# A change to a kernel

A Trainium2 kernel in raw Bass. Each change is traced through the code before it is run; then its result is given, and at the end why.

## The kernel

This version passes the check below. Parts that the changes do not touch are left out, as marked.

~~~python
from contextlib import ExitStack
import concourse.bass as bass
# ... lines 3 to 8 stand in the diff
P = 128
G = 4
NH = 16
DH = 16
HC = P // DH
KC = 2
# ... lines 15 to 20 stand in the diff
        self.handle, self.per, self.credit, self.step = handle, per, credit, step
    def at(self, i, k):
        return i * (self.per * self.step) + (k + self.credit) * self.step
def gated_xattn_moe(nc, x, ctx_in, mask, g_xattn, g_ffn, Wq, bq, Wkv, bkv, Wp, bp, Wg, bg, W1, b1, W2, b2, out):
    NB, S, D = x.shape
# ... lines 26 to 37 stand in the diff
            for sig in signals:
                eng.sem_inc(sig.handle, sig.credit * sig.step)
        wq = sb("wq", [P, KC, D])
        wkv = sb("wkv", [P, KC, 2 * D])
        wp = sb("wp", [P, KC, D])
        wg = sb("wg", [P, KC, E])
        w1 = sb("w1", [P, E, KC, H])
        w2 = sb("w2", [P, E, HK, D])
        b1c = sb("b1c", [P, E, HK])
        bqk = sb("bqk", [P, 2, KC])
        bv_row = sb("bv_row", [P, D])
        bp_row = sb("bp_row", [P, D])
        bg_row = sb("bg_row", [P, E])
        b2_e = sb("b2_e", [E, D])
        gate_in = sb("gate_in", [P, 2])
        gate_tanh = sb("gate_tanh", [P, 2])
        tbp_row = sb("tbp_row", [P, D])
        ident = sb("ident", [P, P])
        head_mask = sb("head_mask", [P, HC])
        bq4 = sb("bq4", [P, KC])
        half = sb("half", [P, G])
        expert_no = sb("expert_no", [P, E])
# ... lines 60 to 66 left out
        xn = sb("xn", [P, G, D])
        xb = sb("xb", [P, G, D])
        xT = sb("xT", [P, KC, G * P])
        cT = sb("cT", [P, KC, G * P])
        qT = sb("qT", [P, KC, G * P])
        kT = sb("kT", [P, KC, G * P])
        v = sb("v", [P, G, D])
        vbd = sb("vbd", [P, 2, NH, P])
        kbd = sb("kbd", [P, 2, HC, P])
# ... lines 76 to 80 left out
        rzT = sb("rzT", [P, KC, P])
        aT = sb("aT", [P, KC, P])
        x1 = sb("x1", [P, G, D])
        stat2 = sb("stat2", [P, G, 6])
# ... lines 85 to 91 stand in the diff
        prob = sb("prob", [P, G, E])
        top = sb("top", [P, G, 8])
        topi = sb("topi", [P, G, 8], U32)
        topf = sb("topf", [P, G, 2])
# ... lines 96 to 104 stand in the diff
        psW = ps("psW", [P, 512])
        bank = [psS[:, j // 2, 4 * (j % 2):4 * (j % 2) + 4, :].rearrange("p h k -> p (h k)") for j in range(4)]
        w_ld = signal("w_ld")
# ... lines 108 to 111 left out
        x_ld = signal("x_ld", step=16)
        c_ld = signal("c_ld", step=16)
        m_ld = signal("m_ld", step=16)
        mv_rdy = signal("mv_rdy")
        rstd_rdy = signal("rstd_rdy", 1)
        xn_rdy = signal("xn_rdy", 1, credit=1)
        xb_rdy = signal("xb_rdy", 1, credit=1)
        st1 = signal("st1", 10, credit=1)
        ev1 = signal("ev1", 8)
        v_rdy = signal("v_rdy", 2)
        kbd_rdy = signal("kbd_rdy", UNITS)
        vbd_rdy = signal("vbd_rdy", UNITS, credit=1)
        s_rdy = signal("s_rdy", UNITS, credit=2)
        sm_rdy = signal("sm_rdy", UNITS, credit=1)
        mx_rdy = signal("mx_rdy", UNITS)
        p_rdy = signal("p_rdy", UNITS, credit=2)
        rz_rdy = signal("rz_rdy", UNITS, credit=2)
        pt_rdy = signal("pt_rdy", 2 * UNITS, credit=5)
        ptd = signal("ptd", UNITS, credit=1)
        pta = signal("pta", UNITS, credit=1)
        pv_rdy = signal("pv_rdy", UNITS, credit=4)
        r_rdy = signal("r_rdy", G, credit=1)
        r_ev = signal("r_ev", G)
        a_rdy = signal("a_rdy", G, credit=1)
        proj_rdy = signal("proj_rdy", G, credit=1)
        x1_rdy = signal("x1_rdy", G, credit=1)
# ... lines 138 to 140 left out
        t2_rdy = signal("t2_rdy", KC)
        t2_ev = signal("t2_ev", KC)
        lg_rdy = signal("lg_rdy")
        lm_rdy = signal("lm_rdy")
        ex_rdy = signal("ex_rdy")
        gate_rdy = signal("gate_rdy")
        gt_rdy = signal("gt_rdy")
# ... lines 148 to 164 stand in the diff
            w = ap.shape[-1]
            assert (n - 1) * step + m <= w
            return bass.AP(ap.tensor, ap.offset, [ap.ap[0], [step, n], [1, m]])
        N_W = 17
        def pass_gate(eng):
            eng.sem_inc(passed.handle, 1)
        @block.sync
        def _(sp):
            loads = [
# ... lines 174 to 178 left out
                (bqk[:, 1, :], bkv[0:D].rearrange("(c p) -> p c", p=P)),
                (bv_row[:], bkv[D:2 * D].rearrange("(a n) -> a n", a=1).to_broadcast([P, D])),
                (bp_row[:], bp.rearrange("(a n) -> a n", a=1).to_broadcast([P, D])),
                (bg_row[:], bg.rearrange("(a n) -> a n", a=1).to_broadcast([P, E])),
                (b2_e[:], b2),
                (gate_in[:, 0:1], g_xattn.rearrange("(a n) -> a n", a=1).to_broadcast([P, 1])),
                (gate_in[:, 1:2], g_ffn.rearrange("(a n) -> a n", a=1).to_broadcast([P, 1])),
                (b1c[:], b1.rearrange("e (c p) -> p e c", p=P)),
                (w1[:, 0:E // 2], W1[0:E // 2].rearrange("e (c p) n -> p e c n", p=P)),
                (w2[:, 0:E // 2], W2[0:E // 2].rearrange("e (c p) n -> p e c n", p=P)),
                (w1[:, E // 2:], W1[E // 2:].rearrange("e (c p) n -> p e c n", p=P)),
                (w2[:, E // 2:], W2[E // 2:].rearrange("e (c p) n -> p e c n", p=P)),
            ]
            assert len(loads) == N_W
            with nc.allow_non_contiguous_dma(reason="bias columns, once"):
                for dst, src in loads:
                    sp.dma_start(dst, src).then_inc(w_ld.handle, 16)
            with sp.Fori(0, NG) as i:
                sp.wait_ge(xb_rdy.handle, xb_rdy.at(i, 0))
                sp.wait_ge(xn_rdy.handle, xn_rdy.at(i, 0))
                sp.dma_start(xg[:], xr[i]).then_inc(x_ld.handle, 16)
                sp.wait_ge(st1.handle, st1.at(i, 0))
# ... lines 201 to 215 stand in the diff
            pool.affine_select(out=head_mask[:], in_=head_mask[:], compare_op=ALU.is_ge, fill=0.0, base=0,
                               pattern=[[-DH, HC]], channel_multiplier=1).then_inc(const.handle, 1)
            pool.wait_ge(const.handle, 7)
# ... lines 219 to 225 stand in the diff
            pool.wait_ge(const.handle, 9)
            with pool.Fori(0, NG) as i:
                pool.wait_ge(mv_rdy.handle, mv_rdy.at(i, 1))
                pass_gate(pool)
                pool.tensor_scalar(var_eps[:], mv[:, :, 1], LN_EPS, None, ALU.add).then_inc(pool_step.handle, 1)
                pool.wait_ge(pool_step.handle, pool_step.at(i, 1))
                pool.tensor_tensor(rstd[:], var_eps[:], half[:], ALU.pow).then_inc(rstd_rdy.handle, 1)
                pool.wait_ge(x1_rdy.handle, x1_rdy.at(i, 0))
                pool.tensor_tensor(xb[:], xg[:], tbp_row[:].unsqueeze(1).to_broadcast([P, G, D]), ALU.add).then_inc(xb_rdy.handle, 1)
                for u in range(UNITS):
                    b, c = u // KC, u % KC
                    if u == 0:
                        pool.wait_ge(ev1.handle, ev1.at(i, 8))
                    pool.wait_ge(s_rdy.handle, s_rdy.at(i, u - 1))
                    pool.tensor_tensor(kbd[:, u % 2], kT[:, c, b * P:(b + 1) * P].unsqueeze(1).to_broadcast([P, HC, P]),
                                       head_mask[:].unsqueeze(2).to_broadcast([P, HC, P]), ALU.mult).then_inc(kbd_rdy.handle, 1)
                    if u == 0:
                        pool.wait_ge(v_rdy.handle, v_rdy.at(i, 2))
                    pool.wait_ge(pv_rdy.handle, pv_rdy.at(i, u - 3))
                    pass_gate(pool)
                    dst = vbd[:, b % 2, c * HC:(c + 1) * HC, :].rearrange("p h k -> p (h k)")
                    pool.tensor_copy(strided(dst, HC, P + DH, DH), v[:, b, c * P:(c + 1) * P].rearrange("p (h d) -> p h d", h=HC)
                                     ).then_inc(vbd_rdy.handle, 1)
# ... lines 249 to 260 stand in the diff
            act.activation(gate_tanh[:], gate_in[:], ACT.Tanh).then_inc(tanh_rdy.handle, 1)
            act.activation(bq4[:], bqk[:, 0, :], ACT.Copy, scale=0.25).then_inc(act_step.handle, 1)
            act.wait_ge(act_step.handle, 1)
            give_credit(act, p_rdy, h_act, pta)
            with act.Fori(0, NG) as i:
                for j in range(8):
                    act.wait_ge(st1.handle, st1.at(i, j + 1))
                    c = j % 2
                    if j < 4:
                        dst = (xT, cT)[j // 2]
                        act.activation(dst[:, c], bank[j % 4], ACT.Copy).then_inc(ev1.handle, 1)
                    elif j < 6:
                        act.activation(qT[:, c], bank[j % 4], ACT.Identity, bias=bq4[:, c:c + 1], scale=0.25).then_inc(ev1.handle, 1)
                    else:
                        act.activation(kT[:, c], bank[j % 4], ACT.Identity, bias=bqk[:, 1, c:c + 1]).then_inc(ev1.handle, 1)
                def second_half(u):
                    act.wait_ge(pt_rdy.handle, pt_rdy.at(i, 2 * u + 2))
                    act.wait_ge(pv_rdy.handle, pv_rdy.at(i, u - 1))
                    act.activation(pT[:, u % 2, 1], psP[:, 1], ACT.Copy).then_inc(pta.handle, 1)
                    if u % 2 == 1:
                        b = u // 2
                        act.wait_ge(r_rdy.handle, r_rdy.at(i, b + 1))
                        act.wait_ge(a_rdy.handle, a_rdy.at(i, b))
                        act.activation(rzT[:].rearrange("p c k -> p (c k)"), psA[:, 2:4].rearrange("p c k -> p (c k)"),
                                       ACT.Copy).then_inc(r_ev.handle, 1)
                for u in range(UNITS):
                    act.wait_ge(mx_rdy.handle, mx_rdy.at(i, u + 1))
                    act.wait_ge(rz_rdy.handle, rz_rdy.at(i, u - 1))
                    for h in range(HC):
                        ins = act.activation(s[:, u % 3, h], s[:, u % 3, h], ACT.Exp, bias=nmax[:, u % 2, h:h + 1],
# ... lines 291 to 294 left out
                second_half(UNITS - 1)
                for c in range(KC):
                    act.wait_ge(t2_rdy.handle, t2_rdy.at(i, c + 1))
                    act.activation(x2T[:, c], bank[c], ACT.Copy).then_inc(t2_ev.handle, 1)
                act.wait_ge(lm_rdy.handle, lm_rdy.at(i, 1))
# ... lines 300 to 317 stand in the diff
                ins.then_inc(dve_step.handle, 1)
                dve.wait_ge(dve_step.handle, i * DVE_STEPS + steps[0])
                if alone:
                    pass_gate(dve)
            def mark(ins):
                steps[0] += 1
                ins.then_inc(dve_step.handle, 1)
            def fence(i):
                dve.wait_ge(dve_step.handle, i * DVE_STEPS + steps[0])
# ... lines 327 to 332 stand in the diff
                    ins = dve.bn_stats(stat[:, b], xg[:, b])
                link(ins, i, alone=True)
                for b in range(G):
# ... lines 336 to 339 left out
                for b in range(G):
                    ins = dve.tensor_scalar(xn[:, b], xg[:, b], mv[:, b, 0:1], rstd[:, b:b + 1], ALU.subtract, ALU.mult)
                ins.then_inc(xn_rdy.handle, 1)
                for j in range(2):
                    dve.wait_ge(st1.handle, st1.at(i, 9 + j))
                    if j == 0:
                        dve.wait_ge(vbd_rdy.handle, vbd_rdy.at(i, 0))
                    dve.tensor_tensor(v[:, 2 * j:2 * j + 2], bank[j].rearrange("p (b n) -> p b n", b=2),
                                      bv_row[:].unsqueeze(1).to_broadcast([P, 2, D]), ALU.add).then_inc(v_rdy.handle, 1)
                dve.wait_ge(m_ld.handle, m_ld.at(i, 1))
                def row_max(u):
                    b = u // KC
                    dve.wait_ge(s_rdy.handle, s_rdy.at(i, u + 1))
                    dve.wait_ge(pt_rdy.handle, pt_rdy.at(i, 2 * u - 4))
                    dve.tensor_tensor(s[:, u % 3], psS[:, u % 2], mg[:, b].unsqueeze(1).to_broadcast([P, HC, P]),
                                      ALU.add).then_inc(sm_rdy.handle, 1)
                    dve.wait_ge(sm_rdy.handle, sm_rdy.at(i, u + 1))
                    dve.wait_ge(p_rdy.handle, p_rdy.at(i, u - 1))
                    dve.tensor_reduce(nmax[:, u % 2], s[:, u % 3], AX_X, ALU.max, negate=True).then_inc(mx_rdy.handle, 1)
                def residual(b):
# ... lines 360 to 365 stand in the diff
                    dve.wait_ge(p_rdy.handle, p_rdy.at(i, u + 1))
                    dve.wait_ge(r_rdy.handle, r_rdy.at(i, u // 2))
                    dve.reciprocal(rz[:, u % 2], z[:, u % 2].unsqueeze(2).to_broadcast([P, HC, DH])).then_inc(rz_rdy.handle, 1)
                    dve.wait_ge(pt_rdy.handle, pt_rdy.at(i, 2 * u + 1))
                    dve.wait_ge(pv_rdy.handle, pv_rdy.at(i, u - 1))
                    dve.tensor_copy(pT[:, u % 2, 0], psP[:, 0]).then_inc(ptd.handle, 1)
                def normalize(b):
                    dve.wait_ge(pv_rdy.handle, pv_rdy.at(i, 2 * b + 2))
                    dve.wait_ge(r_ev.handle, r_ev.at(i, b + 1))
                    dve.wait_ge(proj_rdy.handle, proj_rdy.at(i, b))
                    dve.tensor_tensor(aT[:], psA[:, 0:2], rzT[:], ALU.mult).then_inc(a_rdy.handle, 1)
                row_max(0)
                for u in range(UNITS):
                    if u + 1 < UNITS:
# ... lines 380 to 387 left out
                dve.wait_ge(x1_rdy.handle, x1_rdy.at(i, G))
                for b in range(G):
                    ins = dve.bn_stats(stat2[:, b], x1[:, b])
                link(ins, i, alone=True)
                for b in range(G):
                    ins = dve.bn_aggr(mv2[:, b], stat2[:, b])
                ins.then_inc(mv2_rdy.handle, 1)
                dve.wait_ge(mv2_rdy.handle, mv2_rdy.at(i, 1))
                dve.wait_ge(rstd2_rdy.handle, rstd2_rdy.at(i, 1))
# ... lines 397 to 402 stand in the diff
                link(dve.tensor_reduce(nlmax[:], logit[:], AX_X, ALU.max), i)
                dve.tensor_tensor(logit[:], logit[:], nlmax[:].unsqueeze(2).to_broadcast([P, G, E]), ALU.subtract
                                  ).then_inc(lm_rdy.handle, 1)
                dve.wait_ge(ex_rdy.handle, ex_rdy.at(i, 1))
                pass_gate(dve)
                for b in range(G):
                    link(dve.max(top[:, b], prob[:, b]), i, alone=True)
                    mark(dve.max_index(topi[:, b], top[:, b], prob[:, b]))
# ... lines 411 to 451 stand in the diff
                        pe.wait_ge(ev1.handle, ev1.at(i, j - 3))
                    elif j >= 8:
                        pe.wait_ge(ev1.handle, ev1.at(i, j - 3))
                    if j < 4:
                        if j == 0:
                            pe.wait_ge(xn_rdy.handle, xn_rdy.at(i, 1))
# ... lines 458 to 460 left out
                        for b in range(G):
                            ins = pe.transpose(bank[j][:, b * P:(b + 1) * P], src[:, b, c * P:(c + 1) * P], ident[:])
                    elif j < 8:
# ... lines 464 to 468 left out
                        for k in range(KC):
                            ins = pe.matmul(bank[j % 4], w[:, k, c * P:(c + 1) * P], src[:, k], start=(k == 0), stop=(k == KC - 1))
                    else:
                        for b in range(2 * (j - 8), 2 * (j - 8) + 2):
                            o = bank[j % 4][:, (b % 2) * D:(b % 2 + 1) * D]
                            for k in range(KC):
                                ins = pe.matmul(o, cT[:, k, b * P:(b + 1) * P], wkv[:, k, D:2 * D], start=(k == 0), stop=(k == KC - 1))
                    ins.then_inc(st1.handle, 1)
                def scores(u):
                    b, c = u // KC, u % KC
                    if u < 2:
                        pe.wait_ge(v_rdy.handle, v_rdy.at(i, 2))
                        pe.wait_ge(ev1.handle, ev1.at(i, 8))
                    if u >= 2:
                        pe.wait_ge(sm_rdy.handle, sm_rdy.at(i, u - 1))
                    pe.wait_ge(kbd_rdy.handle, kbd_rdy.at(i, u + 1))
                    for j in range(2):
                        ins = pe.matmul(psS[:, u % 2, 4 * j:4 * j + 4], qT[:, c, b * P:(b + 1) * P], kbd[:, u % 2, 4 * j:4 * j + 4],
                                        start=True, stop=True)
                    ins.then_inc(s_rdy.handle, 1)
                def probs_transposed(u):
                    pe.wait_ge(p_rdy.handle, p_rdy.at(i, u + 1))
                    for j in range(2):
                        pe.wait_ge((ptd, pta)[j].handle, (ptd, pta)[j].at(i, u))
                        for h in range(4):
                            ins = pe.transpose(psP[:, j, h * P:(h + 1) * P], s[:, u % 3, 4 * j + h], ident[:])
                        ins.then_inc(pt_rdy.handle, 1)
                def attention_out(u):
                    b, c = u // KC, u % KC
                    pe.wait_ge(vbd_rdy.handle, vbd_rdy.at(i, u + 1))
                    if c == 0:
                        pe.wait_ge(a_rdy.handle, a_rdy.at(i, b))
                    for j in range(2):
                        pe.wait_ge((ptd, pta)[j].handle, (ptd, pta)[j].at(i, u + 1))
                        for h in range(4):
                            hh = 4 * j + h
                            ins = pe.matmul(psA[:, c], vbd[:, b % 2, c * HC + hh], pT[:, u % 2, j, h * P:(h + 1) * P],
                                            start=(hh == 0), stop=(hh == HC - 1))
                    ins.then_inc(pv_rdy.handle, 1)
                    if c == 1:
                        pe.wait_ge(rz_rdy.handle, rz_rdy.at(i, u + 1))
                        for k in range(KC):
                            ins = pe.transpose(psA[:, 2 + k], rz[:, k].rearrange("p h d -> p (h d)"), ident[:])
                        ins.then_inc(r_rdy.handle, 1)
                def project(b):
                    pe.wait_ge(a_rdy.handle, a_rdy.at(i, b + 1))
                    pe.wait_ge(x1_rdy.handle, x1_rdy.at(i, b))
                    if b == 0:
                        pe.wait_ge(yb_ev.handle, yb_ev.at(i, 0))
# ... lines 518 to 529 stand in the diff
                project(G - 1)
                pe.wait_ge(xn2_rdy.handle, xn2_rdy.at(i, 1))
                for c in range(KC):
                    for b in range(G):
                        ins = pe.transpose(bank[c][:, b * P:(b + 1) * P], xn2[:, b, c * P:(c + 1) * P], ident[:])
                    ins.then_inc(t2_rdy.handle, 1)
                pe.wait_ge(t2_ev.handle, t2_ev.at(i, KC))
                for b in range(G):
# ... lines 538 to 577 stand in the diff
    import numpy as _np
    import concourse.bacc as _bacc
    from concourse import mybir as _mybir
    from concourse.bass_utils import run_bass_kernel_spmd as _run
    nc = _bacc.Bacc("TRN2", target_bir_lowering=False, num_devices=1)
    arrays, args = {}, []
    for name in _INS:
# ... lines 585 to 591 stand in the diff
~~~

## The check

Each version is built for the chip and then run in the instruction-level simulator with its race detector on. The run must end, and the outputs must be finite and agree with the reference within bounds. A version can fail by a data race, a semaphore race, a deadlock, NaN or inf, wrong values, a read of memory that it has not written, or a refusal by the build. The simulator fills memory that was never written with NaN and refuses most reads of bytes that still belong to an earlier tile.

## Change 1, to the kernel above

~~~diff
--- before.py
+++ after.py
@@ -3,6 +3,8 @@
 from concourse import mybir
 F32 = mybir.dt.float32
 U32 = mybir.dt.uint32
+I32 = mybir.dt.int32
+BF16 = mybir.dt.bfloat16
 ALU = mybir.AluOpType
 ACT = mybir.ActivationFunctionType
 AX_X = mybir.AxisListType.X
@@ -15,6 +17,9 @@
 LN_EPS = 1e-5
 TEMP = 5.0
 GATE_EPS = 1e-9
+T = 2
+TOP = 2
+RING = 4
 UNITS = G * KC
 class Signal:
     def __init__(self, handle, per, credit, step):
@@ -26,12 +31,23 @@
     E, _, H = W1.shape
     NG = NB // G
     HK = H // P
+    N = NB * S
+    TR = T * P
+    TILES = TOP * N // TR + E - 1
+    LISTED = TILES + 2
+    CAP = N + TR
+    W = D + E + 8
+    ID = D + E
+    DUMMY = E * CAP
+    x_rows = nc.dram_tensor("routed_rows", (E * CAP + TR, W), F32, kind="Internal").ap()
     assert S == P and D == KC * P and ctx_in.shape[1] == P and NH * DH == D
     with ExitStack() as stack:
         def sb(name, shape, dt=F32):
             return stack.enter_context(nc.sbuf_tensor(name, shape, dt))
         def ps(name, shape):
             return stack.enter_context(nc.psum_tensor(name, shape, F32))
+        def part(buf, size):
+            return buf.rearrange("p a b c -> p (a b c)")[:, 0:size]
         def signal(name, per=1, credit=0, step=1):
             return Signal(stack.enter_context(nc.semaphore(name)), per, credit, step)
         def give_credit(eng, *signals):
@@ -85,7 +101,6 @@
         mv2 = sb("mv2", [P, G, 2])
         var_eps2 = sb("var_eps2", [P, G])
         rstd2 = sb("rstd2", [P, G])
-        xn2 = sb("xn2", [P, G, D])
         x2T = sb("x2T", [P, KC, G * P])
         logit = sb("logit", [P, G, E])
         nlmax = sb("nlmax", [P, G])
@@ -96,9 +111,41 @@
         one1 = sb("one1", [P, G, E])
         one2 = sb("one2", [P, G, E])
         gsum = sb("gsum", [P, G])
-        gate = sb("gate", [P, G, E])
         gateT = sb("gateT", [E, G, P])
-        hT = sb("hT", [P, 2, HK, G * P])
+        rows = sb("rows", [P, G, W])
+        xn2 = rows[:, :, 0:D]
+        gate = rows[:, :, D:D + E]
+        pick = sb("pick", [P, G, E])
+        pick16 = sb("pick16", [P, G, E], BF16)
+        before16 = sb("before16", [P, P], BF16)
+        ones16 = sb("ones16", [P, P], BF16)
+        base = sb("base", [P, E])
+        slot = sb("slot", [P, G, E])
+        dest = sb("dest", [P, TOP, G])
+        dest_no = sb("dest_no", [P, TOP, G], U32)
+        token = sb("token", [P, G])
+        erow = sb("erow", [P, E])
+        MAXT = N // TR
+        tile_edge = sb("tile_edge", [1, MAXT])
+        over = sb("over", [1, E, MAXT])
+        n_tiles = sb("n_tiles", [1, E])
+        ends = sb("ends", [1, E])
+        tile_no = sb("tile_no", [1, LISTED])
+        past = sb("past", [1, LISTED, E])
+        past_n = sb("past_n", [1, LISTED, E])
+        t_exp = sb("t_exp", [1, LISTED])
+        t_row = sb("t_row", [1, LISTED])
+        pad_row = sb("pad_row", [1, E], I32)
+        tile_exp = sb("tile_exp", [1, LISTED], I32)
+        tile_row = sb("tile_row", [1, LISTED], I32)
+        pad_rows = sb("pad_rows", [P, T, W])
+        pad_id = sb("pad_id", [P, T])
+        xt = part(s[:], RING * T * W).rearrange("p (r a w) -> p r a w", r=RING, a=T)
+        xeT = sb("xeT", [P, 2, KC, TR])
+        w1s = part(vbd[:], 2 * KC * H).rearrange("p (s c n) -> p s c n", s=2, c=KC)
+        b1s = sb("b1s", [P, 2, HK])
+        hT = part(kbd[:], 2 * HK * TR).rearrange("p (s m n) -> p s m n", s=2, m=HK)
+        y = sb("y", [P, 2, T, D])
         psS = ps("psS", [P, 2, HC, P])
         psP = ps("psP", [P, 2, 4 * P])
         psA = ps("psA", [P, 4, P])
@@ -148,17 +195,31 @@
         gt_ev = signal("gt_ev")
         yb_rdy = signal("yb_rdy", G // 2)
         yb_ev = signal("yb_ev", G // 2, credit=1)
-        h_rdy = signal("h_rdy", E * HK)
-        h_act = signal("h_act", E * HK, credit=1)
-        y_rdy = signal("y_rdy", E * G)
-        y_add = signal("y_add", E * G, credit=1)
-        stored = signal("stored", step=16)
+        pick_rdy = signal("pick_rdy")
+        rank_rdy = signal("rank_rdy")
+        dest_rdy = signal("dest_rdy", credit=1)
+        scattered = signal("scattered", TOP * G, credit=1, step=16)
+        table_rdy = signal("table_rdy")
+        pads_set = signal("pads_set")
+        pads_stored = signal("pads_stored")
+        xt_ld = [signal(f"xt_ld{k}", step=16) for k in range(RING)]
+        tile_done = signal("tile_done", credit=RING)
+        w1s_rdy = signal("w1s_rdy")
+        xe_rdy = signal("xe_rdy")
+        xe_ev = signal("xe_ev", credit=1)
+        h_rdy = signal("h_rdy", 2)
+        h_act = signal("h_act", 2, credit=4)
+        y_rdy = signal("y_rdy", credit=2)
+        y_ev = signal("y_ev", credit=2)
+        added = signal("added", T, step=16)
+        stored = signal("stored", credit=1, step=16)
         act_step = signal("act_step")
         passed = signal("passed")
+        setup = signal("setup")
         pool_step = signal("pool_step", 2)
         xr = x.rearrange("(n g) s d -> n s g d", g=G)
         cr = ctx_in.rearrange("(n g) s d -> n s g d", g=G)
-        outr = out.rearrange("(n g) s d -> n s g d", g=G)
+        outr = out[0:N].rearrange("(n g s) d -> n s g d", g=G, s=S)
         mr = mask.rearrange("(n g) a b k -> n (a b) (g k)", g=G)
         block = stack.enter_context(nc.Block())
         def strided(ap, n, step, m):
@@ -201,15 +262,47 @@
                 sp.dma_start(cg[:], cr[i]).then_inc(c_ld.handle, 16)
                 sp.wait_ge(sm_rdy.handle, sm_rdy.at(i, 0))
                 sp.dma_start(mg[:].rearrange("p g k -> p (g k)"), mr[i].to_broadcast([P, G * P])).then_inc(m_ld.handle, 16)
+            sp.wait_ge(table_rdy.handle, 1)
+            for e in range(E):
+                row = sp.value_load(pad_row[0:1, e:e + 1], min_val=0, max_val=E * CAP - TR)
+                sp.dma_start(x_rows[bass.ds(row, TR), :].rearrange("(a p) w -> p a w", p=P), pad_rows[:]).then_inc(pads_stored.handle, 16)
+            sp.wait_ge(scattered.handle, scattered.at(NG, 0))
+            sp.wait_ge(pads_stored.handle, 16 * E)
+            def load_tile(i, k):
+                j = i * RING + k
+                sp.wait_ge(tile_done.handle, tile_done.at(j, 1 - RING))
+                row = sp.value_load(tile_row[0:1, bass.ds(j, 1)], min_val=0, max_val=DUMMY)
+                sp.dma_start(xt[:, k], x_rows[bass.ds(row, TR), :].rearrange("(a p) w -> p a w", p=P)).then_inc(xt_ld[k].handle, 16)
+            with sp.Fori(0, TILES // RING) as i:
+                for k in range(RING):
+                    load_tile(i, k)
+            for k in range(TILES % RING):
+                load_tile(TILES // RING, k)
         @block.gpsimd
         def _(pool):
-            n = 0
             pool.memset(ident[:], 0.0).then_inc(const.handle, 1)
             pool.memset(head_mask[:], 1.0).then_inc(const.handle, 1)
             pool.memset(vbd[:], 0.0).then_inc(const.handle, 1)
             pool.memset(half[:], -0.5).then_inc(const.handle, 1)
             pool.iota(expert_no[:], pattern=[[1, E]], base=0, channel_multiplier=0,
                       allow_small_or_imprecise_dtypes=True).then_inc(const.handle, 1)
+            pool.iota(erow[:], pattern=[[CAP, E]], base=0, channel_multiplier=0,
+                      allow_small_or_imprecise_dtypes=True).then_inc(setup.handle, 1)
+            pool.iota(token[:], pattern=[[P, G]], base=0, channel_multiplier=1,
+                      allow_small_or_imprecise_dtypes=True).then_inc(setup.handle, 1)
+            pool.iota(tile_edge[:], pattern=[[TR, MAXT]], base=0, channel_multiplier=0,
+                      allow_small_or_imprecise_dtypes=True).then_inc(setup.handle, 1)
+            pool.iota(tile_no[:], pattern=[[1, LISTED]], base=0, channel_multiplier=0,
+                      allow_small_or_imprecise_dtypes=True).then_inc(setup.handle, 1)
+            pool.memset(rows[:], 0.0).then_inc(setup.handle, 1)
+            pool.memset(pad_rows[:], 0.0).then_inc(setup.handle, 1)
+            pool.memset(ones16[:], 1.0).then_inc(setup.handle, 1)
+            pool.memset(before16[:], 1.0).then_inc(setup.handle, 1)
+            pool.wait_ge(setup.handle, 8)
+            pool.affine_select(out=before16[:], in_=before16[:], compare_op=ALU.is_gt, fill=0.0, base=0,
+                               pattern=[[1, P]], channel_multiplier=-1).then_inc(setup.handle, 1)
+            pool.iota(pad_rows[:, :, ID].bitcast(U32), pattern=[[0, T]], base=N, channel_multiplier=1).then_inc(setup.handle, 1)
+            pool.wait_ge(setup.handle, 10)
             pool.wait_ge(const.handle, 5)
             pool.affine_select(out=ident[:], in_=ident[:], compare_op=ALU.not_equal, fill=1.0, base=0,
                                pattern=[[-1, P]], channel_multiplier=1).then_inc(const.handle, 1)
@@ -219,7 +312,9 @@
             pool.affine_select(out=head_mask[:], in_=head_mask[:], compare_op=ALU.is_ge, fill=0.0, base=DH - 1,
                                pattern=[[DH, HC]], channel_multiplier=-1).then_inc(const.handle, 1)
             pool.wait_ge(const.handle, 8)
-            give_credit(pool, xb_rdy, vbd_rdy)
+            give_credit(pool, xb_rdy, vbd_rdy, tile_done)
+            pool.dma_start(x_rows[DUMMY:DUMMY + TR, :].rearrange("(a p) w -> p a w", p=P), pad_rows[:]).then_inc(scattered.handle, 16)
+            pool.dma_start(out[N:N + P, :], pad_rows[:, 0, 0:D]).then_inc(stored.handle, 16)
             pool.wait_ge(w_ld.handle, 16 * N_W)
             pool.wait_ge(tanh_rdy.handle, 1)
             pool.tensor_scalar(tbp_row[:], bp_row[:], gate_tanh[:, 0:1], None, ALU.mult).then_inc(const.handle, 1)
@@ -249,12 +344,42 @@
                 pool.wait_ge(mv2_rdy.handle, mv2_rdy.at(i, 1))
                 pass_gate(pool)
                 pool.tensor_scalar(var_eps2[:], mv2[:, :, 1], LN_EPS, None, ALU.add).then_inc(pool_step.handle, 1)
+                pool.wait_ge(scattered.handle, scattered.at(i, 0))
                 pool.wait_ge(pool_step.handle, pool_step.at(i, 2))
                 pool.tensor_tensor(rstd2[:], var_eps2[:], half[:], ALU.pow).then_inc(rstd2_rdy.handle, 1)
-                pool.wait_ge(y_add.handle, y_add.at(i, E * G))
+                pool.wait_ge(dest_rdy.handle, dest_rdy.at(i, 1))
+                pass_gate(pool)
+                for k in range(TOP):
+                    for b in range(G):
+                        pool.indirect_dma_start(x_rows, bass.IndirectOffsetOnAxis(ap=dest_no[:, k, b:b + 1], axis=0),
+                                                rows[:, b, :], None).then_inc(scattered.handle, 16)
+                pool.wait_ge(yb_ev.handle, yb_ev.at(i, G // 2))
                 pass_gate(pool)
                 pool.dma_start(outr[i], x1[:]).then_inc(stored.handle, 16)
-                pool.wait_ge(stored.handle, stored.at(i, 1))
+            def first_weights(j, s):
+                e = pool.value_load(tile_exp[0:1, bass.ds(j, 1)], min_val=0, max_val=E - 1)
+                pool.tensor_copy(b1s[:, s], b1c[:, bass.ds(e, 1), :].rearrange("p e m -> p (e m)"))
+                pool.tensor_copy(w1s[:, s].rearrange("p c n -> p (c n)"), w1[:, bass.ds(e, 1)].rearrange("p e c n -> p (e c n)")).then_inc(w1s_rdy.handle, 1)
+            pool.wait_ge(table_rdy.handle, 1)
+            for j in range(2):
+                first_weights(j, j)
+            pool.wait_ge(stored.handle, stored.at(NG, 0))
+            def add_tile(i, k):
+                j = i * RING + k
+                pool.wait_ge(y_ev.handle, y_ev.at(j, 1))
+                pass_gate(pool)
+                for a in range(T):
+                    pool.indirect_dma_start(out, bass.IndirectOffsetOnAxis(ap=xt[:, k, a, ID:ID + 1].bitcast(U32), axis=0),
+                                            y[:, k % 2, a, :], None, compute_op=ALU.add).then_inc(added.handle, 16)
+                first_weights(j + 2, k % 2)
+                pool.wait_ge(added.handle, added.at(j, T))
+                pool.sem_inc(tile_done.handle, 1)
+            with pool.Fori(0, TILES // RING) as i:
+                for k in range(RING):
+                    add_tile(i, k)
+            for k in range(TILES % RING):
+                add_tile(TILES // RING, k)
+            pool.wait_ge(stored.handle, stored.at(NG, 0))
         @block.scalar
         def _(act):
             act.wait_ge(w_ld.handle, 16 * N_W)
@@ -300,18 +425,26 @@
                 act.activation(prob[:], logit[:], ACT.Exp, scale=1.0 / TEMP).then_inc(ex_rdy.handle, 1)
                 act.wait_ge(gt_rdy.handle, gt_rdy.at(i, 1))
                 act.activation(gateT[:].rearrange("e g k -> e (g k)"), bank[2][0:E, :], ACT.Copy).then_inc(gt_ev.handle, 1)
-                for e in range(E):
-                    for m in range(HK):
-                        n = e * HK + m
-                        act.wait_ge(h_rdy.handle, h_rdy.at(i, n + 1))
-                        if m == 0 and e > 1:
-                            act.wait_ge(y_rdy.handle, y_rdy.at(i, (e - 1) * G))
-                        act.activation(hT[:, e % 2, m], bank[n % 4], ACT.Gelu, bias=b1c[:, e, m:m + 1]).then_inc(h_act.handle, 1)
+            def gelu_tile(i, k):
+                j = i * RING + k
+                for q in range(2):
+                    act.wait_ge(h_rdy.handle, h_rdy.at(j, q + 1))
+                    if q == 0:
+                        act.wait_ge(y_rdy.handle, y_rdy.at(j, -1))
+                    for m in range(2 * q, 2 * q + 2):
+                        ins = act.activation(hT[:, k % 2, m], bank[2 * (k % 2) + q][:, (m % 2) * TR:(m % 2 + 1) * TR], ACT.Gelu,
+                                             bias=b1s[:, k % 2, m:m + 1])
+                    ins.then_inc(h_act.handle, 1)
+            with act.Fori(0, TILES // RING) as i:
+                for k in range(RING):
+                    gelu_tile(i, k)
+            for k in range(TILES % RING):
+                gelu_tile(TILES // RING, k)
         @block.vector
         def _(dve):
-            give_credit(dve, xn_rdy, sm_rdy, rz_rdy, ptd, a_rdy, x1_rdy, yb_ev, y_add)
+            give_credit(dve, xn_rdy, sm_rdy, rz_rdy, ptd, a_rdy, x1_rdy, yb_ev, dest_rdy, xe_ev, y_ev)
             dve_step = signal("dve_step")
-            DVE_STEPS = 23
+            DVE_STEPS = 31
             steps = [0]
             def link(ins, i, alone=False):
                 steps[0] += 1
@@ -327,6 +460,8 @@
             dve.wait_ge(w_ld.handle, 16 * N_W)
             dve.wait_ge(tanh_rdy.handle, 1)
             dve.wait_ge(const.handle, 9)
+            dve.wait_ge(setup.handle, 10)
+            dve.tensor_copy(base[:], erow[:])
             with dve.Fori(0, NG) as i:
                 dve.wait_ge(x_ld.handle, x_ld.at(i, 1))
                 for b in range(G):
@@ -360,6 +495,7 @@
                     dve.wait_ge(proj_rdy.handle, proj_rdy.at(i, b + 1))
                     if b == 0:
                         dve.wait_ge(xb_rdy.handle, xb_rdy.at(i, 1))
+                        dve.wait_ge(stored.handle, stored.at(i, 0))
                     dve.scalar_tensor_tensor(x1[:, b], psW[:, 0:D], gate_tanh[:, 0:1], xb[:, b], ALU.mult, ALU.add
                                              ).then_inc(x1_rdy.handle, 1)
                 def first_half(u):
@@ -397,6 +533,8 @@
                 for b in range(G):
                     ins = dve.tensor_scalar(xn2[:, b], x1[:, b], mv2[:, b, 0:1], rstd2[:, b:b + 1], ALU.subtract, ALU.mult)
                 ins.then_inc(xn2_rdy.handle, 1)
+                link(dve.tensor_copy(rows[:, :, ID].bitcast(U32), token[:]), i)
+                mark(dve.tensor_scalar(token[:], token[:], float(G * P), None, ALU.add))
                 dve.wait_ge(lg_rdy.handle, lg_rdy.at(i, 1))
                 link(dve.tensor_tensor(logit[:], psW[:, 0:G * E].rearrange("p (g e) -> p g e", g=G),
                                        bg_row[:].unsqueeze(1).to_broadcast([P, G, E]), ALU.add), i)
@@ -411,41 +549,88 @@
                 fence(i)
                 link(dve.tensor_copy(topf[:], topi[:, :, 0:2]), i)
                 mark(dve.tensor_tensor(gsum[:], top[:, :, 0], top[:, :, 1], ALU.add))
-                for k, one in enumerate((one1, one2)):
-                    link(dve.tensor_tensor(one[:], expert_no[:].unsqueeze(1).to_broadcast([P, G, E]),
-                                           topf[:, :, k:k + 1].to_broadcast([P, G, E]), ALU.is_equal), i)
-                    mark(dve.tensor_tensor(one[:], one[:], top[:, :, k:k + 1].to_broadcast([P, G, E]), ALU.mult))
-                fence(i)
-                link(dve.tensor_tensor(gate[:], one1[:], one2[:], ALU.add), i)
-                mark(dve.tensor_reduce(nlmax[:], prob[:], AX_X, ALU.add))
-                fence(i)
+                mark(dve.tensor_tensor(one1[:], expert_no[:].unsqueeze(1).to_broadcast([P, G, E]),
+                                       topf[:, :, 0:1].to_broadcast([P, G, E]), ALU.is_equal))
+                link(dve.tensor_tensor(one2[:], expert_no[:].unsqueeze(1).to_broadcast([P, G, E]),
+                                       topf[:, :, 1:2].to_broadcast([P, G, E]), ALU.is_equal), i)
+                dve.tensor_tensor(pick16[:], one1[:], one2[:], ALU.add).then_inc(pick_rdy.handle, 1)
+                mark(dve.tensor_tensor(slot[:], one1[:], top[:, :, 0:1].to_broadcast([P, G, E]), ALU.mult))
+                link(dve.tensor_tensor(pick[:], one2[:], top[:, :, 1:2].to_broadcast([P, G, E]), ALU.mult), i)
+                mark(dve.tensor_tensor(gate, slot[:], pick[:], ALU.add))
+                link(dve.tensor_reduce(nlmax[:], prob[:], AX_X, ALU.add), i)
                 link(dve.scalar_tensor_tensor(gsum[:], nlmax[:], GATE_EPS, gsum[:], ALU.mult, ALU.add), i)
                 link(dve.reciprocal(nlmax[:], gsum[:]), i)
                 link(dve.tensor_scalar(nlmax[:], nlmax[:], gate_tanh[:, 1:2], None, ALU.mult), i)
-                dve.tensor_tensor(gate[:], gate[:], nlmax[:].unsqueeze(2).to_broadcast([P, G, E]), ALU.mult
+                dve.tensor_tensor(gate, gate, nlmax[:].unsqueeze(2).to_broadcast([P, G, E]), ALU.mult
                                   ).then_inc(gate_rdy.handle, 1)
+                dve.wait_ge(rank_rdy.handle, rank_rdy.at(i, 1))
+                link(dve.tensor_tensor(slot[:], bank[3][:, 0:G * E].rearrange("p (g e) -> p g e", g=G),
+                                       base[:].unsqueeze(1).to_broadcast([P, G, E]), ALU.add), i)
+                link(dve.tensor_tensor(base[:], base[:], bank[3][:, G * E:(G + 1) * E], ALU.add), i)
+                for k, one in enumerate((one1, one2)):
+                    link(dve.tensor_tensor(one[:], one[:], slot[:], ALU.mult), i)
+                    link(dve.tensor_reduce(dest[:, k], one[:], AX_X, ALU.add), i)
+                dve.tensor_copy(dest_no[:], dest[:]).then_inc(dest_rdy.handle, 1)
                 for j in range(G // 2):
                     dve.wait_ge(yb_rdy.handle, yb_rdy.at(i, j + 1))
                     dve.tensor_tensor(x1[:, 2 * j:2 * j + 2], x1[:, 2 * j:2 * j + 2], psW[:].rearrange("p (b n) -> p b n", b=2), ALU.add
                                       ).then_inc(yb_ev.handle, 1)
                 dve.wait_ge(yb_ev.handle, yb_ev.at(i, G // 2))
-                dve.wait_ge(gate_rdy.handle, gate_rdy.at(i, 1))
-                for e in range(E):
-                    for b in range(G):
-                        n = e * G + b
-                        dve.wait_ge(y_rdy.handle, y_rdy.at(i, n + 1))
-                        if e:
-                            dve.wait_ge(y_add.handle, y_add.at(i, n - G + 1))
-                        dve.scalar_tensor_tensor(x1[:, b], psP[:, n % 2, 0:D], gate[:, b, e:e + 1], x1[:, b], ALU.mult, ALU.add
-                                                 ).then_inc(y_add.handle, 1)
-            assert steps[0] == DVE_STEPS, steps[0]
+            per_loop = steps[0]
+            def chain(ins):
+                steps[0] += 1
+                ins.then_inc(dve_step.handle, 1)
+                dve.wait_ge(dve_step.handle, NG * DVE_STEPS + steps[0] - per_loop)
+            chain(dve.tensor_tensor(ends[:], base[0:1], erow[0:1], ALU.subtract))
+            chain(dve.tensor_tensor(over[:], ends[:].unsqueeze(2).to_broadcast([1, E, MAXT]),
+                                    tile_edge[:].unsqueeze(1).to_broadcast([1, E, MAXT]), ALU.is_gt))
+            chain(dve.tensor_reduce(n_tiles[:], over[:], AX_X, ALU.add))
+            chain(dve.tensor_copy(ends[:], n_tiles[:]))
+            for e in range(1, E):
+                chain(dve.tensor_tensor(ends[:, e:e + 1], ends[:, e:e + 1], ends[:, e - 1:e], ALU.add))
+            chain(dve.tensor_tensor(past[:], tile_no[:].unsqueeze(2).to_broadcast([1, LISTED, E]),
+                                    ends[:].unsqueeze(1).to_broadcast([1, LISTED, E]), ALU.is_ge))
+            chain(dve.tensor_tensor(past_n[:], past[:], n_tiles[:].unsqueeze(1).to_broadcast([1, LISTED, E]), ALU.mult))
+            chain(dve.tensor_reduce(t_exp[:], past[:], AX_X, ALU.add))
+            chain(dve.tensor_reduce(t_row[:], past_n[:], AX_X, ALU.add))
+            chain(dve.tensor_tensor(t_row[:], tile_no[:], t_row[:], ALU.subtract))
+            chain(dve.tensor_scalar(t_row[:], t_row[:], float(TR), None, ALU.mult))
+            chain(dve.scalar_tensor_tensor(t_row[:], t_exp[:], float(CAP), t_row[:], ALU.mult, ALU.add))
+            chain(dve.tensor_scalar(t_row[:], t_row[:], float(DUMMY), None, ALU.min))
+            chain(dve.tensor_scalar(t_exp[:], t_exp[:], float(E - 1), None, ALU.min))
+            chain(dve.tensor_copy(tile_row[:], t_row[:]))
+            chain(dve.tensor_copy(tile_exp[:], t_exp[:]))
+            dve.tensor_copy(pad_row[:], base[0:1]).then_inc(table_rdy.handle, 1)
+            def x_out(i, k):
+                j = i * RING + k
+                dve.wait_ge(xe_rdy.handle, xe_rdy.at(j, 1))
+                dve.tensor_copy(xeT[:, k % 2].rearrange("p c n -> p (c n)"), psW[:]).then_inc(xe_ev.handle, 1)
+            def y_out(i, k):
+                j = i * RING + k
+                e = dve.value_load(tile_exp[0:1, bass.ds(j, 1)], min_val=0, max_val=E - 1)
+                dve.wait_ge(y_rdy.handle, y_rdy.at(j, 1))
+                dve.wait_ge(tile_done.handle, tile_done.at(j, -1))
+                for a in range(T):
+                    ins = dve.tensor_scalar(y[:, k % 2, a], psP[:, k % 2, a * D:(a + 1) * D], xt[:, k, a, bass.ds(e + D, 1)], None, ALU.mult)
+                ins.then_inc(y_ev.handle, 1)
+            x_out(0, 0)
+            x_out(0, 1)
+            with dve.Fori(0, TILES // RING) as i:
+                for k in range(RING):
+                    x_out(i + (k + 2) // RING, (k + 2) % RING)
+                    y_out(i, k)
+            for k in range(TILES % RING):
+                if k + 2 < TILES % RING:
+                    x_out(TILES // RING, k + 2)
+                y_out(TILES // RING, k)
+            assert per_loop == DVE_STEPS, per_loop
         @block.tensor
         def _(pe):
-            give_credit(pe, st1, s_rdy, pt_rdy, pv_rdy, r_rdy, proj_rdy)
+            give_credit(pe, st1, s_rdy, pt_rdy, pv_rdy, r_rdy, proj_rdy, y_rdy)
             pe.wait_ge(w_ld.handle, 16 * N_W)
             pe.wait_ge(const.handle, 8)
             with pe.Fori(0, NG) as i:
-                pe.wait_ge(h_act.handle, h_act.at(i, 0))
+                pe.wait_ge(dest_rdy.handle, dest_rdy.at(i, 0))
                 for j in range(10):
                     c = j % 2
                     if j >= 4 and j < 8:
@@ -518,12 +703,12 @@
                     for k in range(KC):
                         ins = pe.matmul(psW[:, 0:D], aT[:, k], wp[:, k], start=(k == 0), stop=(k == KC - 1))
                     ins.then_inc(proj_rdy.handle, 1)
-                pe.wait_ge(y_add.handle, y_add.at(i, 0))
                 scores(0)
+                scores(1)
                 for u in range(UNITS):
-                    if u + 1 < UNITS:
-                        scores(u + 1)
                     probs_transposed(u)
+                    if u + 2 < UNITS:
+                        scores(u + 2)
                     if u >= 2 and u % 2 == 0:
                         project(u // 2 - 1)
                     attention_out(u)
@@ -538,40 +723,70 @@
                     for k in range(KC):
                         ins = pe.matmul(psW[:, b * E:(b + 1) * E], x2T[:, k, b * P:(b + 1) * P], wg[:, k], start=(k == 0), stop=(k == KC - 1))
                 ins.then_inc(lg_rdy.handle, 1)
-                def hidden(e):
-                    for m in range(HK):
-                        n = e * HK + m
-                        if n >= 4:
-                            pe.wait_ge(h_act.handle, h_act.at(i, n - 3))
-                        if n == 0:
-                            pe.wait_ge(gt_ev.handle, gt_ev.at(i, 1))
-                        for k in range(KC):
-                            ins = pe.matmul(bank[n % 4], w1[:, e, k, m * P:(m + 1) * P], x2T[:, k], start=(k == 0), stop=(k == KC - 1))
-                        ins.then_inc(h_rdy.handle, 1)
-                def expert_out(e):
-                    pe.wait_ge(h_act.handle, h_act.at(i, (e + 1) * HK))
-                    for b in range(G):
-                        n = e * G + b
-                        if n >= 2:
-                            pe.wait_ge(y_add.handle, y_add.at(i, n - 1))
-                        for m in range(HK):
-                            ins = pe.matmul(psP[:, n % 2, 0:D], hT[:, e % 2, m, b * P:(b + 1) * P], w2[:, e, m], start=(m == 0), stop=(m == HK - 1))
-                        ins.then_inc(y_rdy.handle, 1)
+                pe.wait_ge(pick_rdy.handle, pick_rdy.at(i, 1))
+                pe.matmul(bank[3][:, 0:G * E], before16[:], pick16[:].rearrange("p g e -> p (g e)"), start=True, stop=False, skip_group_check=True)
+                for b in range(G - 1):
+                    pe.matmul(bank[3][:, (b + 1) * E:G * E].rearrange("p (g e) -> p g e", e=E), ones16[:],
+                              pick16[:, b:b + 1].to_broadcast([P, G - 1 - b, E]), start=False, stop=False, skip_group_check=True)
+                for b in range(G):
+                    ins = pe.matmul(bank[3][:, G * E:(G + 1) * E], ones16[:], pick16[:, b], start=False, stop=(b == G - 1), skip_group_check=True)
+                ins.then_inc(rank_rdy.handle, 1)
                 pe.wait_ge(gate_rdy.handle, gate_rdy.at(i, 1))
                 for b in range(G):
                     ins = pe.transpose(bank[2][0:E, b * P:(b + 1) * P], gate[:, b], ident[:])
                 ins.then_inc(gt_rdy.handle, 1)
-                hidden(0)
+                pe.wait_ge(gt_ev.handle, gt_ev.at(i, 1))
                 for j in range(G // 2):
                     if j:
                         pe.wait_ge(yb_ev.handle, yb_ev.at(i, j))
                     for b in range(2 * j, 2 * j + 2):
                         ins = pe.matmul(psW[:, (b % 2) * D:(b % 2 + 1) * D], gateT[:, b], b2_e[:], start=True, stop=True)
                     ins.then_inc(yb_rdy.handle, 1)
-                for e in range(E):
-                    if e + 1 < E:
-                        hidden(e + 1)
-                    expert_out(e)
+            def tile_transposed(i, k):
+                j = i * RING + k
+                pe.wait_ge(xt_ld[k].handle, xt_ld[k].at(i, 1))
+                pe.wait_ge(xe_ev.handle, xe_ev.at(j, 0))
+                for c in range(KC):
+                    for a in range(T):
+                        ins = pe.transpose(psW[:, (c * T + a) * P:(c * T + a + 1) * P], xt[:, k, a, c * P:(c + 1) * P], ident[:])
+                ins.then_inc(xe_rdy.handle, 1)
+            def hidden(i, k):
+                j = i * RING + k
+                pe.wait_ge(xe_ev.handle, xe_ev.at(j, 1))
+                pe.wait_ge(w1s_rdy.handle, w1s_rdy.at(j, 1))
+                for q in range(2):
+                    pe.wait_ge(h_act.handle, h_act.at(j, q - 3))
+                    for m in range(2 * q, 2 * q + 2):
+                        for c in range(KC):
+                            ins = pe.matmul(bank[2 * (k % 2) + q][:, (m % 2) * TR:(m % 2 + 1) * TR], w1s[:, k % 2, c, m * P:(m + 1) * P],
+                                            xeT[:, k % 2, c], start=(c == 0), stop=(c == KC - 1))
+                    ins.then_inc(h_rdy.handle, 1)
+            def expert_out(i, k):
+                j = i * RING + k
+                e = pe.value_load(tile_exp[0:1, bass.ds(j, 1)], min_val=0, max_val=E - 1)
+                pe.wait_ge(h_act.handle, h_act.at(j, 2))
+                pe.wait_ge(y_ev.handle, y_ev.at(j, -1))
+                for a in range(T):
+                    for m in range(HK):
+                        ins = pe.matmul(psP[:, k % 2, a * D:(a + 1) * D], hT[:, k % 2, m, a * P:(a + 1) * P],
+                                        w2[:, bass.ds(e, 1), m].rearrange("p e n -> p (e n)"), start=(m == 0), stop=(m == HK - 1))
+                ins.then_inc(y_rdy.handle, 1)
+            pe.wait_ge(yb_ev.handle, yb_ev.at(NG, 0))
+            pe.wait_ge(table_rdy.handle, 1)
+            tile_transposed(0, 0)
+            hidden(0, 0)
+            tile_transposed(0, 1)
+            with pe.Fori(0, TILES // RING) as i:
+                for k in range(RING):
+                    hidden(i + (k + 1) // RING, (k + 1) % RING)
+                    tile_transposed(i + (k + 2) // RING, (k + 2) % RING)
+                    expert_out(i, k)
+            for k in range(TILES % RING):
+                if k + 1 < TILES % RING:
+                    hidden(TILES // RING, k + 1)
+                if k + 2 < TILES % RING:
+                    tile_transposed(TILES // RING, k + 2)
+                expert_out(TILES // RING, k)
 _INS = ['x', 'ctx_1024', 'mask_Bx1x1xS2_ff0', 'g_xattn', 'g_ffn', 'L0_xattn_Wq', 'L0_xattn_bq', 'L0_xattn_Wkv', 'L0_xattn_bkv',
         'L0_xattn_Wp', 'L0_xattn_bp', 'L0_ffn_Wg', 'L0_ffn_bg', 'L0_ffn_W1', 'L0_ffn_b1', 'L0_ffn_W2', 'L0_ffn_b2']
 def kernel(**inputs):
@@ -585,7 +800,8 @@
         a = _np.ascontiguousarray(inputs[name])
         arrays[f"in_{name}"] = a
         args.append(nc.dram_tensor(f"in_{name}", a.shape, _mybir.dt.from_np(a.dtype), kind="ExternalInput").ap())
-    args.append(nc.dram_tensor("out_0", inputs['x'].shape, _mybir.dt.float32, kind="ExternalOutput").ap())
+    nb, s, d = inputs['x'].shape
+    args.append(nc.dram_tensor("out_0", (nb * s + P, d), _mybir.dt.float32, kind="ExternalOutput").ap())
     gated_xattn_moe(nc, *args)
     r = _run(nc, [arrays], core_ids=[0])
-    return r.results[0]["out_0"]
+    return r.results[0]["out_0"][0:nb * s].reshape(nb, s, d)
~~~

### Trace

1. The hunks, in order.
- Constants: `I32`, `BF16`, `T = 2`, `TOP = 2`, `RING = 4`; sizes `TR = 256`, `TILES`, `LISTED`, `CAP`, `W`, `ID`, `DUMMY`; DRAM `x_rows`; helper `part`.
- Buffers: `xn2` and `gate` become views of `rows`; routing and table buffers are added; `xt` aliases `s`, `w1s` aliases `vbd`, `hT` aliases `kbd`; new `xeT`, `b1s`, `y`.
- Signals: `y_add` goes; `pick_rdy`, `rank_rdy`, `dest_rdy`, `scattered`, `table_rdy`, `pads_set`, `pads_stored`, `xt_ld0..3`, `tile_done`, `w1s_rdy`, `xe_rdy`, `xe_ev`, `y_ev`, `added`, `setup` come; `y_rdy`, `stored` get credits, and that of `h_act` goes from 1 to 4.
- `outr` covers `out[0:N]`.
- Sync: pad stores, ring of tile loads.
- GpSimd: setup, two seed DMAs, scatter of `rows`, `first_weights`, accumulating scatter.
- Scalar: `gelu_tile` replaces the expert loop.
- Vector: `base`, `token`, ranks from `bank[3]`, tile table, `x_out`, `y_out`.
- Tensor: `scores` one step earlier, rank matmuls, tile pipeline.
- Host: `out_0` gains P rows.

2. Is `base` ordered between its first write and its first read? The write is `dve.tensor_copy(base[:], erow[:])`. It carries no `then_inc`, and no wait follows it. The first read is in trip 0, the `slot[:]` add of `base[:].unsqueeze(1)`. The Trainium skill, VectorE: DVE Perf Modes, states that a same-engine read after a write is not safe without a semaphore, and that one intervening DVE instruction removed the stale read in measurement. Between write and read VectorE waits many times on its own later instructions (`link` after `bn_stats`, `sm_rdy`, `x1_rdy`). The Trainium skill, PSUM — Partial Sum Buffer, gives the VectorE queue as strict FIFO. Those self-waits stand between the two accesses, and the order rests on them.

3. Step count. Printed increments per trip: two `bn_stats` links (2), token link and mark (4), logit add and max (6), top loop 4 × 2 (14), `topf`, `gsum`, `one1`, `one2` (18), `slot`, `pick`, `gate`, reduce (22), three links (25), `slot` and `base` (27), the k loop 2 × 2 (31). This equals `DVE_STEPS = 31`. As a cross-check, the old printed code gives 2 + 2 + 8 + 2 + 4 + 2 + 3 = 23, so the left-out lines add none. `chain` then waits for NG·31 + 1, + 2 and so on.

4. Reuse of `rows` and `dest_no`. The scatter of trip i−1 reads both. `scattered.at(i, 0)` = (8i + 1)·16: the seed DMA gives 16 and each trip gives 128, so it means every scatter issued so far. GpSimd waits on it before `rstd2_rdy`, and VectorE writes `xn2`, ID, `gate` and `dest_no` only after `rstd2_rdy`. The writes to `gate` and ID precede `dest_rdy` through the links in the k loop. `xn2` precedes the token link. Columns past ID hold the memset zeros. `stored.at(i, 0)` = 16(i + 1) counts the seed plus i stores, and it guards `x1` in `residual(0)`; store i cannot issue before that wait, since it needs `yb_ev`.

5. Rank matmuls in `bank[3]`. The first has `start=True`, 128 partitions, columns 0:4E; it clears the written-bits of the whole bank. The next three add onto columns E:4E. The totals at 4E:5E find clear bits, so b = 0 overwrites and b = 1..3 add. `before16` keeps entries where column − partition > 0, so token m counts earlier tokens. bf16 ones are exact. Bank 3 is `psS[:, 1, 4:8]`, last read by `row_max(7)`, long before `pick_rdy`. TensorE meanwhile writes `bank[2]` and `psW`, other banks. The next trip's writes to bank 3 follow `dest_rdy.at(i, 0)` = i + 1, one credit plus i increments.

6. Does the earlier `scores` deadlock? `scores(u+2)` needs `sm_rdy` ≥ `row_max(u)`, done already, and `kbd_rdy` for u+2. GpSimd reaches kbd(u+2) after `s_rdy.at(i, u+1)` (scores u) and after vbd(u+1), which waits `pv_rdy.at(i, u-2)`; with credit 4 and at u = 3 that is two completions, units 0 and 1. TensorE has issued those. `scores(1)` needs vbd(0), which waits on `v_rdy` and older work only. No cycle forms.

7. Tile pipeline credits. `tile_done` starts at 4 and reads 5 + j after tile j. Load j waits `at(j, -3)` = j + 1: tile 0 passes, tile 4 needs 5, tile 0 finished. `y_out(j)` waits j + 3: tile 2 needs tile 0 added, which frees `y[:, 0]`. `h_act.at(j, q-3)` = 2j + q + 1 against credit 4: j = 2, q = 0 needs 5, gelu (0, 0), the same `bank[0]`. `expert_out(j)` needs 2j + 6, both halves of tile j. `y_rdy.at(j, -1)` = j + 1 frees `hT` from tile j−2. `first_weights(j+2)` follows `y_ev(j)`, hence `expert_out(j)`, gelu(j) and `hidden(j)`. `xeT[:, k%2]` is rewritten after `xe_rdy(j+2)`, which TensorE raises after issuing `hidden(j)` and `hidden(j+1)`, matmuls completing in program order. Each wait names its slot's last user.

8. Loop tail. The loop looks ahead two tiles. 2N/TR = NB, a multiple of 4, so `TILES % RING` = (E − 1) % 4. With E a multiple of 4 it is 3: the tail loads tiles 4n..4n+2, transposes 4n+2 and runs hidden for 4n+1 and 4n+2. E is not printed; the eight-wide `dve.max` and `top[P, G, 8]` fit E ≥ 8. `first_weights(TILES+1)` reads the last of `LISTED` entries.

9. Aliases. `s` was last used in attention; the loads into `xt` follow `table_rdy`, after VectorE's last trip. The size of `s`, from slices `s[:, u % 3, h]`, is 3·8·128 = 3072 elements, against 8·W = 2176 for E = 8. `vbd` holds 4096 against 4H; `kbd` holds 2048 against 512·HK, and `gelu_tile` fixes HK = 4: 2048 and 2048 fit. `w1s` is written after `table_rdy`.

10. DRAM. Pads for expert e cover `base[e]` to `base[e]` + 255, disjoint from scattered rows, inside `CAP`. A tile ends at most 255 rows past the count, so every row read is written; surplus tiles clamp to `DUMMY`, written by the seed. Pad rows carry IDs N + p, unique inside one DMA. The two accumulating DMAs of a tile (a = 0, 1) are in flight together, and where both hold pad rows in partition p they both add into row N + p. The Trainium skill, DMA: Bandwidth & Descriptors, warns that an accumulate beside another access can lose a write. The gate of those rows is 0 and the host discards them, so values are unharmed, but no wait orders the two DMAs. A last tile with fewer than 128 real rows, or any dummy tile, has this overlap: a = 0 and a = 1 both get `base=N` from `pattern=[[0, T]]`. Tiles number at most `TILES`, so such a tile is all but certain.

11. Further unordered DRAM pairs. The eight scatters of a trip name all of `x_rows` as destination but write disjoint rows. Across tiles the adds are ordered by `added.at(j, T)`. The `b1s` copy has no increment of its own; `w1s_rdy` rides on the following GpSimd copy, and ScalarE reads `b1s` through `h_rdy`. Each core handles its own partitions in order, so the second copy's completion covers it.

12. Weighing. Credits, counts, aliases and table arithmetic close. The one finding that does not close is step 10: two accumulating DMAs read and write rows N..N+127 of `out` with `added` waited on only after both are issued. It is present on every schedule, and it arrives at the first padded or dummy tile. Whether the detector follows data-dependent rows is something the Trainium skill does not say. A build refusal over register-offset operands would come earlier but rests on nothing printed. The forecast is a data race on the pad rows of `out`.

Verdict before the run: it fails with a data race (chance of passing: 42 in 100).

### Result

The version failed with a data race.

~~~text
RaceCondition: Single-core race (core 0)
READ(out_0) without proper synchronization with prior op WRITE(out_0) that updates added to 304, but this READ only waited on added >= 288. Both are SDMA packets (numbered per (queue, engine) ring, over the whole run, in the order their producers registered them): prior is packet #164 on SWDGE queue 0 (qPoolDynamic) engine 5; current is packet #165 on SWDGE queue 0 (qPoolDynamic) engine 5: same ring (engine 5), but no packet from #164 up to (not including) #165 carries DMB, and a bit on the later packet itself orders nothing before it. Remedy: DMB on the earlier packet (or one between them) if [cut]
Prior Instruction I-629 :  PL DMACopy out=[dt.float32@out_0_set:[[256, 8320], [1, 256]]] in=[dt.float32@y_set+512:[[1024, 128], [1, 256]], dt.uint32@s_set+808:[[3072, 128], [1, 1]], R[Pool_last_index_627]] queue=qPoolDynamic mode=Copy oob_is_err=True cce_op=AluOpType.add single_packet=False ant_dge_precooked=False  update:S[added]+=16
Current Instruction I-632 :  PL DMACopy out=[dt.float32@out_0_set:[[256, 8320], [1, 256]]] in=[dt.float32@y_set+768:[[1024, 128], [1, 256]], dt.uint32@s_set+1080:[[3072, 128], [1, 1]], R[Pool_last_index_630]] queue=qPoolDynamic mode=Copy oob_is_err=True cce_op=AluOpType.add single_packet=False ant_dge_precooked=False  update:S[added]+=16
~~~

## Trying a fix

Step 10 found it: I-629 and I-632 are `add_tile`'s adds `a = 0` and `a = 1`. With `j = 9`, `added` reaches 304 after the first, while the last wait gave 288. The second needs a wait for the first; the remedy text is cut.

~~~diff
--- before.py
+++ after.py
@@ -370,4 +370,7 @@
                 pass_gate(pool)
                 for a in range(T):
+                    if a:
+                        pool.wait_ge(added.handle, added.at(j, a))
+                        pass_gate(pool)
                     pool.indirect_dma_start(out, bass.IndirectOffsetOnAxis(ap=xt[:, k, a, ID:ID + 1].bitcast(U32), axis=0),
                                             y[:, k % 2, a, :], None, compute_op=ALU.add).then_inc(added.handle, 16)
~~~

At tile 9 the new wait is for 304, the full count of the first add, so the second reads `out` after that write has landed. The wait at the end of each tile already orders the next one. The new wait needs only a DMA already issued, so it cannot deadlock, and no total of `added` changes. The remaining risk is a fault in later tiles, the tail or the values, which the stop at tile 9 hid. Chance of passing: 86 in 100.

The patched version passed the check.

The pass confirms that one wait between the two adds clears the reported pair, and that no later tile, tail or value hid a fault that the check finds; the patched version was not run on a chip. The patch cures the fault. It gives up the overlap of the two adds in every tile, including tiles with 128 or more real rows, where the destinations are distinct. No other printed place needs the same mend.

## Why change 1 failed

The Trainium skill, DMA: Bandwidth & Descriptors, decides it: an accumulate must wait for an earlier DMA on the same bytes, and a shared ring orders no read after a write. Before the change VectorE added into `x1` behind `y_add` waits.

On a chip an addition could be lost, but it is a zero-gated value in rows the host slices off, so only the checker objects (not run).

The trace in hindsight. Step 10 decided it. The result answers step 12's doubt: the detector reported the pair, and only at tile 9, which suggests that it follows the rows. The build accepted the register-offset operands. The message also confirms step 8's guess, since the index columns of a = 0 and a = 1 lie W = 272 apart, which gives E = 8.

Step 6 is false: "at u = 3 that is two completions, units 0 and 1". In trip 0 `pv_rdy.at(i, 1)` is 5 against credit 4, so it is one completion, unit 0.

Step 10's "both add into row N + p" holds only for a tile without real rows. With c real rows in the tile, the row is N + (p − c) mod 128.

Steps 8 and 9 inferred E and the shape of `s` from their printed uses, since neither value is printed; the message shows 3072 for `s`. Step 12's "first padded or dummy tile" is too wide: as step 10 says, a padded tile overlaps only with fewer than 128 real rows.

To carry over. When several accumulating indirect DMAs are issued before one completion wait, check that their destination indices are distinct across all of them, padding and dummy indices included; where two of them share a row, wait for the earlier before issuing the later. The same holds for any accumulating DMA, direct or indirect, beside another access of the same bytes. Discarded rows and zero addends still count as unordered accesses.
